# Transformer tower with attention, Fourier mixing and mixture-of-experts layers

A Trainium2 kernel in raw Bass, and a series of changes to it. Each change is traced through the code, then its result is given.

The kernel gives each engine its own instruction program and orders the programs only by semaphore counts. In the multi-head attention TensorE computes scores into PSUM, ScalarE writes their exponentials to `p_t`, TensorE weighs the values into `pv`, and VectorE divides the result into `o_all`, while the projections and row maxima of the next head run in between. Later stages mix rows by a Fourier transform, run a second attention, and run two expert layers of eight experts. In an expert layer `up` and `down` alternate on TensorE, ScalarE applies Gelu into one of two hidden buffers, VectorE adds each weighted tile to an accumulator, and SP reloads two sets of weight buffers. The semaphores `pv_done`, `o_ready`, `hidden_done`, `hidden_ready`, `expert_done`, `acc_ready` and `experts_loaded` carry these orders, with thresholds computed from the loop registers.

## The inputs

The reference program's inputs, by name, type and shape:

~~~text
x: int32 [2, 1024]
L0_tok_emb_table: float32 [16, 89]
L0_tok_proj_w: float32 [528, 39]
L0_tok_proj_b: float32 [39]
L0_attn_W_in: float32 [128, 1536]
L0_attn_b_in: float32 [1536]
L0_attn_W_out: float32 [512, 128]
L0_attn_b_out: float32 [128]
L0_ffn_pin_w: float32 [256, 128]
L0_ffn_pin_b: float32 [128]
L0_ffn_router_w: float32 [128, 8]
L0_ffn_router_b: float32 [8]
L0_ffn_w1: float32 [8, 128, 512]
L0_ffn_b1: float32 [8, 512]
L0_ffn_w2: float32 [8, 512, 128]
L0_ffn_b2: float32 [8, 128]
L0_ffn_pout_w: float32 [128, 256]
L0_ffn_pout_b: float32 [256]
L0_ffn_ln_g: float32 [128]
L0_ffn_ln_b: float32 [128]
L1_ffn_expert_weights: float32 [1024, 2]
L1_ffn_expert_indices: int32 [1024, 2]
L1_ffn_w1: float32 [8, 128, 512]
L1_ffn_w2: float32 [8, 512, 128]
~~~

## The kernel

This version passes the check below. Parts that the changes do not touch are left out, as marked.

~~~python
from contextlib import ExitStack
import numpy as np
import concourse.bass as bass
from concourse import mybir
P = 128
B, L, D = 2, 1024, 128
VOCAB, D_EMB, D_STFT = 16, 89, 39
N_FFT, N_FREQ, N_FRAMES = 64, 33, 17
NFR = B * N_FRAMES
H, DK = 8, 64
LN_EPS = 1e-5
TB = L // P
NT = B * TB
HALF = 512
SEL_K = 80
VOCAB_AT = 64
VW = 96
QK = DK + 1
NEG = -1.0e9
E, FF = 8, 512
FC = FF // P
RES = 8
M64 = L // 2 // RES
NYQ = B * RES * M64
NF = NYQ + B
FT = 9
FCH = NF // 3
C8 = float(np.sqrt(0.5))
POOL_CONSTS = 12
FOURIER_LOADS = 15
RING = (3, 4)
LOADS = (48, 32)
F32 = mybir.dt.float32
BF16 = mybir.dt.bfloat16
I32 = mybir.dt.int32
U32 = mybir.dt.uint32
ALU = mybir.AluOpType
ACT = mybir.ActivationFunctionType
AX = mybir.AxisListType
def max_chunks():
    return [(j, c, min(HALF, P * (j + 1) - HALF * c)) for j in range(TB) for c in range(2)
            if P * (j + 1) > HALF * c]
def score_chunks():
    out = []
    for half in range(2):
        for i in range(TB):
            first = max(P * i, HALF * half)
            if first < HALF * (half + 1):
                out.append((half, i, first, HALF * (half + 1) - first))
    return out
def tower(nc, a, out):
    m_chunks = max_chunks()
    s_chunks = score_chunks()
    NM, NS = len(m_chunks), len(s_chunks)
    s_first = [sum(c[3] for c in s_chunks[:n]) for n in range(NS + 1)]
    chunk_of = {(half, i): n for n, (half, i, _, _) in enumerate(s_chunks)}
    with ExitStack() as ctx:
        def sb(name, shape, dt=F32):
            return ctx.enter_context(nc.sbuf_tensor(name, shape, dt))
        def sem(name):
            return ctx.enter_context(nc.semaphore(name))
        bank = [ctx.enter_context(nc.psum_tensor(f"bank{i}", [P, HALF], F32)) for i in range(8)]
# ... lines 63 to 72 left out
        ARENA = 29184
        arena = sb("arena", [P, ARENA])
        def part(first, *shape, rows=slice(0, P)):
            n = int(np.prod(shape))
            assert first + n <= ARENA, (first, shape)
            view = arena[rows, first:first + n]
            if len(shape) == 2:
                view = view.rearrange("p (a b) -> p a b", b=shape[1])
            if len(shape) == 3:
                view = view.rearrange("p (a b c) -> p a b c", b=shape[1], c=shape[2])
            return view
# ... lines 84 to 245 left out
        comb_ready_a = sem("comb_ready_a")
        comb_ready_v = sem("comb_ready_v")
        unfold1 = sem("unfold1")
        unfold2 = sem("unfold2")
        unfold3 = sem("unfold3")
        ot_ready = sem("ot_ready")
        ot_norm = sem("ot_norm")
        ot_scaled = sem("ot_scaled")
        h2_ready = sem("h2_ready")
        experts_loaded = [[sem(f"experts_loaded{n}_{i}") for i in range(2)] for n in range(2)]
        hidden_done = [sem("hidden_done0"), sem("hidden_done1")]
        hidden_ready = [sem("hidden_ready0"), sem("hidden_ready1")]
        expert_done = [sem("expert_done0"), sem("expert_done1")]
        acc_ready = [sem("acc_ready0"), sem("acc_ready1")]
        z_ready = sem("z_ready")
        rows2_done = sem("rows2_done")
        rows2_used = sem("rows2_used")
        neg_max_ready = sem("neg_max_ready")
        max2_turned = sem("max2_turned")
# ... lines 265 to 272 left out
        def spectrum(copy, eng, b, ready):
            grouped = xf[:, :, 0:NYQ].rearrange("p c (g m) -> p c g m", m=M64)
            eng.wait_ge(spec_done, 4 * b + 1)
            copy(grouped[:, :, b * RES, :], bank[4 * b][:, 0:2 * M64].rearrange("p (c m) -> p c m", c=2)).then_inc(ready, 1)
            copy(grouped[:, :, b * RES + 4, :], bank[4 * b][:, 256:256 + 2 * M64].rearrange("p (c m) -> p c m", c=2)).then_inc(ready, 1)
            copy(xf[:, :, NYQ + b:NYQ + b + 1], bank[4 * b][:, 2 * M64:2 * M64 + 2].unsqueeze(2)).then_inc(ready, 1)
            for r in range(1, 4):
                eng.wait_ge(spec_done, 4 * b + r + 1)
                pair = grouped[:, :, b * RES + r:b * RES + 9 - r:8 - 2 * r, :]
                copy(pair, bank[4 * b + r][:, 0:4 * M64].rearrange("p (k c m) -> p c k m", k=2, c=2)).then_inc(ready, 1)
        block = ctx.enter_context(nc.Block())
        @block.sync
        def _(sp):
# ... lines 286 to 309 left out
            sp.dma_start(pout_w[:], a["pout_w"].rearrange("p (c d) -> p c d", d=D)).then_inc(fourier_loaded, 16)
            with sp.Fori(0, H - 1) as hd:
                sp.wait_ge(k_done, hd * 4 + 4)
                sp.dma_start(w_head[:], a["w_qk"][bass.ds(hd + 1, 1)].rearrange("o p n -> (o p) n")).then_inc(w_head_loaded, 16)
                sp.wait_ge(q_ready, hd * 4 + 4)
                sp.wait_ge(k_ready, hd * 4 + 4)
                sp.dma_start(b_head[:], a["b_qk"][bass.ds(hd + 1, 1)].rearrange("o p n -> (o p) n")).then_inc(w_head_loaded, 16)
            def load_expert(layer, e, i, bias):
                w1_from, w2_from = (a["w1_f"], a["w2_f"]) if layer == 0 else (a["w1_g"], a["w2_g"])
                sp.dma_start(w1[i][:], w1_from[bass.ds(e, 1)].rearrange("o d f -> (o d) f")).then_inc(experts_loaded[layer][i], 16)
                sp.dma_start(w2[i][:], w2_from[bass.ds(e, 1)].rearrange("o (c p) d -> (o p) c d", p=P)).then_inc(experts_loaded[layer][i], 16)
                if bias:
                    sp.dma_start(b1[i][:], a["b1_f"][bass.ds(e, 1)].rearrange("o p c -> (o p) c")).then_inc(experts_loaded[layer][i], 16)
            def buffers_read(layer, groups, tiles, e):
                sp.wait_ge(hidden_ready[layer], e * groups + groups)
                sp.wait_ge(expert_done[layer], e * tiles + tiles)
            for i in range(2):
                load_expert(0, i, i, True)
            with sp.Fori(0, E - 3, 2) as e:
                for i in range(2):
                    buffers_read(0, FC * 3, FT, e + i)
                    load_expert(0, e + i + 2, i, True)
            for i in range(2):
                buffers_read(0, FC * 3, FT, E - 2 + i)
                load_expert(1, i, i, False)
            sp.wait_ge(h3_ready, NT)
            sp.dma_start(out[L:, :].rearrange("(t p) d -> p t d", p=P), h[:, TB:, :]).then_inc(stored, 16)
            with sp.Fori(0, E - 3, 2) as e:
                for i in range(2):
                    buffers_read(1, FC * 2, TB, e + i)
                    load_expert(1, e + i + 2, i, False)
            sp.wait_ge(acc_ready[1], TB * (E + 1))
            sp.dma_start(out[0:L, :].rearrange("(t p) d -> p t d", p=P), acc_g).then_inc(stored, 16)
            sp.wait_ge(stored, 2 * 16)
        @block.gpsimd
        def _(pool):
# ... lines 346 to 361 left out
            def inverse_roots(n):
                b = n % B
                pool.wait_ge(var_ready, n + 1)
                tiles = slice(b * TB, (b + 1) * TB)
                pool.tensor_tensor(rstd[:, tiles], var_eps[:, tiles], minus_half[:, tiles], ALU.pow).then_inc(rstd_ready, 1)
            inverse_roots(0)
            inverse_roots(1)
            pool.wait_ge(ln_ready, NT)
            pool.wait_ge(attn_loaded, 6 * 16)
            pool.tensor_tensor(base[:], h[:], ln[:], ALU.add).then_inc(base_ready, 1)
            pool.wait_ge(base_ready, 1)
            pool.tensor_tensor(base[:], base[:], b_out[:].unsqueeze(1).broadcast_to([P, NT, D]), ALU.add).then_inc(base_ready, 1)
            def copy_values(hd, b):
                pool.tensor_copy(v_head[b][:, :, 0:DK], v_all[:, b * TB:(b + 1) * TB, bass.ds(hd * DK, DK)]).then_inc(v_head_ready, 1)
            def next_values(hd, b):
                pool.wait_ge(pv_done[1], hd * B + b)
                copy_values(hd + b, 1 - b)
            pool.wait_ge(v_ready, NT)
            copy_values(0, 0)
            with pool.Fori(0, H - 1) as hd:
                next_values(hd, 0)
                next_values(hd, 1)
            next_values(H - 1, 0)
            inverse_roots(2)
            inverse_roots(3)
# ... lines 387 to 392 left out
            pool.wait_ge(fourier_loaded, FOURIER_LOADS * 16)
            pool.tensor_tensor(base[:], h[:], ln[:], ALU.add).then_inc(base_f_ready, 1)
            pool.wait_ge(base_f_ready, 1)
            pool.tensor_tensor(base[:], base[:], ln_b[:].unsqueeze(1).broadcast_to([P, NT, D]), ALU.add).then_inc(base_f_ready, 1)
            inverse_roots(4)
            inverse_roots(5)
# ... lines 399 to 410 left out
        def _(act):
# ... lines 412 to 421 left out
            def features_down(n):
                for i in range(2):
                    act.wait_ge(turned, 2 * n + i + 1)
                    first = (n % B) * L + HALF * i
                    act.copy(ln_t[:, first:first + HALF], bank[4 + i][:]).then_inc(ln_t_ready, 1)
            features_down(0)
            features_down(1)
            def queries(hd, b):
                n = hd * B + b
                for c in range(2):
                    act.wait_ge(q_done, n * 2 + c + 1)
                    act.activation(q_t[b][0:QK, HALF * c:HALF * (c + 1)], pj[c][0:QK, :], ACT.Identity, bias=b_head[:, 0:1]).then_inc(q_ready, 1)
            def exp_head(hd, b, last=False):
                n = hd * B + b
                if not last:
                    queries(hd + b, 1 - b)
                for c, (half, i, first, width) in enumerate(s_chunks):
                    if c == 0 or s_chunks[c - 1][0] != half:
                        act.wait_ge(pv_done[half], n)
                    act.wait_ge(scores_done, n * NS + c + 1)
                    act.activation(p_t[:, s_first[c]:s_first[c] + width], st[c % 2][:, 0:width], ACT.Exp, scale=DK ** -0.5).then_inc(probs_ready, 1)
            act.wait_ge(attn_loaded, 6 * 16)
            act.wait_ge(pool_const, POOL_CONSTS)
            queries(0, 0)
            with act.Fori(0, H - 1) as hd:
                exp_head(hd, 0)
                exp_head(hd, 1)
            exp_head(H - 1, 0)
# ... lines 450 to 462 left out
            for i in range(3):
                act.wait_ge(wsel_turned, i + 1)
                n = min(4, FT - 4 * i) * P
                act.copy(wsel_t[:, 4 * i * P:4 * i * P + n], bank[4 + i][0:E, 0:n]).then_inc(wsel_t_ready, 1)
            def hidden(layer, e, i, groups, width):
                for g in range(groups[0]):
                    act.wait_ge(hidden_done[layer], e * groups[0] + g + 1)
                    c, k = g % FC, g // FC
                    to = (hid_f if layer == 0 else hid_g)[i][:, c, width * k:width * (k + 1)]
                    bias = {"bias": b1[i][:, c:c + 1]} if layer == 0 else {}
                    act.activation(to, bank[g % 2][:, 0:width], ACT.Gelu, **bias).then_inc(hidden_ready[layer], 1)
            def hidden_layer(layer, groups, width):
                hidden(layer, 0, 0, groups, width)
                with act.Fori(0, E - 3, 2) as e:
                    act.wait_ge(expert_done[layer], e * groups[1])
                    hidden(layer, e + 1, 1, groups, width)
                    act.wait_ge(expert_done[layer], e * groups[1] + groups[1])
                    hidden(layer, e + 2, 0, groups, width)
                act.wait_ge(expert_done[layer], (E - 2) * groups[1])
                hidden(layer, E - 1, 1, groups, width)
            hidden_layer(0, (FC * 3, FT), FCH)
            for i in range(3):
                act.wait_ge(moe_turned, i + 1)
                n = min(4 * P, NF - 4 * i * P)
                act.copy(moe_t[:, 4 * i * P:4 * i * P + n], bank[i][:, 0:n]).then_inc(moe_t_ready, 1)
            for i in range(2):
                act.wait_ge(inv_done, i + 1)
                act.copy(comb[:, 2 * i:2 * i + 2], bank[4 + i].rearrange("p (o b d) -> p o b d", o=2, b=B)).then_inc(comb_ready_a, 1)
            features_down(2)
# ... lines 492 to 499 left out
        def _(dve):
# ... lines 501 to 503 left out
            dve.wait_ge(squares, 4)
            dve.scalar_tensor_tensor(out=re_sq, in0=re_sq, scalar=1e-33, in1=im_sq, op0=ALU.max, op1=ALU.add).then_inc(power_ready, 1)
            dve.wait_ge(tok_loaded, 4 * 16)
            dve.wait_ge(enc_done, 1)
            dve.tensor_tensor(tok_tab[0:NFR, D_EMB:D], bank[4][0:NFR, 0:D_STFT], proj_b, ALU.add).then_inc(tab_ready, 1)
            def statistics(n, rows=h):
                b = n % B
                for t in range(b * TB, (b + 1) * TB):
                    dve.bn_stats(stats[:, t, :], rows[:, t, :]).then_inc(stats_done, 1)
                for i, t in enumerate(range(b * TB, (b + 1) * TB)):
                    dve.wait_ge(stats_done, TB * n + i + 1)
                    dve.bn_aggr(mv[:, t, :], stats[:, t, :]).then_inc(mean_done, 1)
                dve.wait_ge(mean_done, TB * (n + 1))
                tiles = slice(b * TB, (b + 1) * TB)
                dve.tensor_scalar(var_eps[:, tiles], mv[:, tiles, 1], LN_EPS, None, ALU.add).then_inc(var_ready, 1)
            def normalise(n, rows=h, to=ln, ready=ln_ready):
                b = n % B
                dve.wait_ge(rstd_ready, n + 1)
                for t in range(b * TB, (b + 1) * TB):
                    dve.tensor_scalar(to[:, t, :], rows[:, t, :], mv[:, t, 0:1], rstd[:, t:t + 1], ALU.subtract, ALU.mult).then_inc(ready, 1)
            dve.wait_ge(h_ready, 2)
            statistics(0)
# ... lines 526 to 532 left out
            for t in range(NT):
                dve.wait_ge(v_done, t + 1)
                dve.tensor_tensor(v_all[:, t, :], bank[t % 4][:], b_v, ALU.add).then_inc(v_ready, 1)
            def keys(hd, b):
                n = hd * B + b
                for c in range(2):
                    dve.wait_ge(k_done, n * 2 + c + 1)
                    dve.tensor_scalar(k_t[b][0:QK, HALF * c:HALF * (c + 1)], pj[c][0:QK, :], b_head[:, 1:2], None, ALU.add).then_inc(k_ready, 1)
            def maxima(hd, b):
                n = hd * B + b
                for m, (j, c, width) in enumerate(m_chunks):
                    dve.wait_ge(rows_done, n * NM + m + 1)
                    if j < 4:
                        to = max_pad[:, j, DK:QK]
                    else:
                        to = max_part[:, 2 * (j - 4) + c:2 * (j - 4) + c + 1]
                    dve.tensor_reduce(to, sm[m % 2][:, 0:width], AX.X, ALU.max, negate=True).then_inc(rows_used, 1)
                dve.wait_ge(rows_used, n * NM + NM)
                pairs = max_part[:].rearrange("p (j c) -> p j c", c=2)
                dve.tensor_tensor(max_pad[:, 4:TB, DK:QK], pairs[:, :, 0:1], pairs[:, :, 1:2], ALU.min).then_inc(max_ready, 1)
            def max_rows(hd, b):
                n = hd * B + b
                for c in range(2):
                    dve.wait_ge(max_turned, n * 2 + c + 1)
                    dve.tensor_copy(q_t[b][DK:QK, HALF * c:HALF * (c + 1)], pj[c][DK:QK, :]).then_inc(max_row_ready, 1)
            def divide(hd, b, half):
                n = hd * B + b
                dve.wait_ge(pv_done[half], n + 1)
                got = pv[half][:, 0:4 * VW].rearrange("p (t w) -> p t w", w=VW)
                scale = o_scale[:, 4 * half:4 * half + 4].unsqueeze(2)
                dve.reciprocal(scale, got[:, :, DK:QK]).then_inc(den_ready[half], 1)
                dve.wait_ge(den_ready[half], n + 1)
                to = o_all[:, b * TB + 4 * half:b * TB + 4 * half + 4, bass.ds(hd * DK, DK)]
                dve.tensor_tensor(to, got[:, :, 0:DK], scale.broadcast_to([P, 4, DK]), ALU.mult).then_inc(o_ready[half], 1)
            def vector_head(hd, b, last=False):
                if not last:
                    keys(hd + b, 1 - b)
                divide(hd, b, 0)
                if not last:
                    maxima(hd + b, 1 - b)
                    max_rows(hd + b, 1 - b)
                divide(hd, b, 1)
            dve.wait_ge(pool_const, POOL_CONSTS)
            keys(0, 0)
            maxima(0, 0)
            max_rows(0, 0)
            with dve.Fori(0, H - 1) as hd:
                vector_head(hd, 0)
                vector_head(hd, 1)
            vector_head(H - 1, 0)
            vector_head(H - 1, 1, last=True)
            dve.wait_ge(base_ready, 2)
            for i in range(4):
                dve.wait_ge(out_done, 4 * i + 4)
                dve.tensor_tensor(h[:, 4 * i:4 * i + 4, :], bank[4 + i].rearrange("p (t d) -> p t d", d=D), base[:, 4 * i:4 * i + 4, :], ALU.add).then_inc(h_ready, 1)
            dve.wait_ge(h_ready, 6)
            statistics(2)
# ... lines 590 to 594 left out
            x8 = ln[:].rearrange("p (b j) d -> p b j d", b=B)
            dve.tensor_tensor(sum4, x8[:, :, 0:4], x8[:, :, 4:8], ALU.add).then_inc(fold1, 1)
            dve.tensor_tensor(dif4, x8[:, :, 0:4], x8[:, :, 4:8], ALU.subtract).then_inc(fold1, 1)
            dve.wait_ge(fold1, 2)
            dve.tensor_tensor(ev2, sum4[:, :, 0:2], sum4[:, :, 2:4], ALU.add).then_inc(fold2, 1)
            dve.tensor_tensor(od2, sum4[:, :, 0:2], sum4[:, :, 2:4], ALU.subtract).then_inc(fold2, 1)
            dve.tensor_tensor(dd, dif4[:, :, 1], dif4[:, :, 3], ALU.subtract).then_inc(fold2, 1)
            dve.tensor_tensor(gg, dif4[:, :, 1], dif4[:, :, 3], ALU.add).then_inc(fold2, 1)
            dve.wait_ge(fold2, 4)
            dve.tensor_tensor(y[:, 0], ev2[:, :, 0], ev2[:, :, 1], ALU.add).then_inc(y_ready, 1)
            dve.tensor_tensor(y[:, 1], ev2[:, :, 0], ev2[:, :, 1], ALU.subtract).then_inc(y_ready, 1)
            for i, (pair, sign, rest) in enumerate(((dd, C8, 0), (dd, -C8, 0), (gg, C8, 2), (gg, -C8, 2))):
                dve.scalar_tensor_tensor(out=y[:, 2 + i], in0=pair, scalar=sign, in1=dif4[:, :, rest], op0=ALU.mult, op1=ALU.add).then_inc(y_ready, 1)
            spectrum(dve.tensor_copy, dve, 1, spec_ready_v)
            dve.wait_ge(fourier_loaded, FOURIER_LOADS * 16)
            dve.wait_ge(router_done, 1)
            dve.tensor_tensor(logits[:], bank[3][:, 0:FT * E].rearrange("p (t e) -> p t e", e=E), router_b[:].unsqueeze(1).broadcast_to([P, FT, E]), ALU.add).then_inc(logits_ready, 1)
            dve.wait_ge(logits_ready, 1)
            for t in range(FT):
# ... lines 614 to 620 left out
            dve.wait_ge(odds_ready, 1)
            dve.tensor_scalar(odds1[:], odds[:], 1.0, None, ALU.add).then_inc(route, 1)
            dve.wait_ge(route, 2)
            dve.reciprocal(share[:, :, 0:1], odds1[:]).then_inc(route, 1)
            dve.wait_ge(route, 3)
            dve.tensor_tensor(share[:, :, 1:2], odds[:], share[:, :, 0:1], ALU.mult).then_inc(route, 1)
            dve.wait_ge(route, 4)
            def weights_of(chosen, shares, nt, to, sig, first, ready):
                numbers = expert_no[:].unsqueeze(1).broadcast_to([P, nt, E])
                for k in range(2):
                    dve.tensor_tensor(pick[k][:, 0:nt], numbers, chosen[:, :, k:k + 1].broadcast_to([P, nt, E]), ALU.is_equal).then_inc(sig, 1)
                for k in range(2):
                    dve.wait_ge(sig, first + k + 1)
                    dve.tensor_tensor(pick[k][:, 0:nt], pick[k][:, 0:nt], shares[:, :, k:k + 1].broadcast_to([P, nt, E]), ALU.mult).then_inc(sig, 1)
                dve.wait_ge(sig, first + 4)
                dve.tensor_tensor(to[:], pick[0][:, 0:nt], pick[1][:, 0:nt], ALU.add).then_inc(ready, 1)
            weights_of(choice[:], share[:], FT, wsel_f, route, 4, wsel_ready)
            for t in range(FT):
                dve.wait_ge(bias_done, t + 1)
                dve.tensor_copy(acc_f[:, t, :], bank[t % 2][:, 0:D]).then_inc(acc_ready[0], 1)
            def accumulate(layer, e, nt, acc, wsel):
                for t in range(nt):
                    rows = 2 if layer == 0 and t == FT - 1 else P
                    dve.wait_ge(acc_ready[layer], e * nt + t + 1)
                    dve.wait_ge(expert_done[layer], e * nt + t + 1)
                    dve.scalar_tensor_tensor(out=acc[0:rows, t, :], in0=bank[2 + t % RING[layer]][0:rows, 0:D], scalar=wsel[0:rows, t, bass.ds(e, 1)], in1=acc[0:rows, t, :], op0=ALU.mult, op1=ALU.add).then_inc(acc_ready[layer], 1)
            dve.wait_ge(wsel_ready, 1)
            with dve.Fori(0, E) as e:
                accumulate(0, e, FT, acc_f, wsel_f)
            for i in range(4):
                dve.wait_ge(of_done, i + 1)
                for k in range(2):
                    which = 0 if i == 0 and k == 0 else 1
                    dve.tensor_tensor(of[:, 2 * i + k], bank[i][:, 256 * k:256 * (k + 1)].rearrange("p (b d) -> p b d", b=B), pout_b[:, which, :].unsqueeze(1).broadcast_to([P, B, D]), ALU.add).then_inc(of_ready, 1)
            for i in range(2, 4):
                dve.wait_ge(inv_done, i + 1)
# ... lines 657 to 669 left out
            for j, (even, odd, scale) in enumerate(((e0, d0, 1.0), (e1, d1, C8), (e2, d2, 1.0), (e3, d3, -C8))):
                dve.scalar_tensor_tensor(out=o8[:, :, j], in0=odd, scalar=scale, in1=even, op0=ALU.mult, op1=ALU.add).then_inc(ot_ready, 1)
                dve.scalar_tensor_tensor(out=o8[:, :, j + 4], in0=odd, scalar=-scale, in1=even, op0=ALU.mult, op1=ALU.add).then_inc(ot_ready, 1)
            dve.wait_ge(ot_ready, 8)
            statistics(4, ot)
# ... lines 675 to 677 left out
            dve.wait_ge(ot_norm, NT)
            dve.tensor_tensor(ot, ot, ln_g[:].unsqueeze(1).broadcast_to([P, NT, D]), ALU.mult).then_inc(ot_scaled, 1)
            dve.wait_ge(ot_scaled, 1)
            dve.wait_ge(base_f_ready, 2)
            dve.tensor_tensor(h[:], ot, base[:], ALU.add).then_inc(h2_ready, 1)
            dve.wait_ge(h2_ready, 1)
            statistics(6)
# ... lines 685 to 687 left out
            for b in range(B):
# ... lines 689 to 696 left out
                for j in range(TB):
# ... lines 698 to 700 left out
                    dve.wait_ge(den2_ready, t + 1)
                    dve.scalar_tensor_tensor(out=h[:, t, :], in0=bank[4 + j % 2][:, 0:D], scalar=den2[:, t:t + 1], in1=h[:, t, :], op0=ALU.mult, op1=ALU.add).then_inc(h3_ready, 1)
            dve.wait_ge(h3_ready, NT)
            statistics(8)
# ... lines 705 to 708 left out
            for t in range(TB):
                dve.tensor_copy(acc_g[:, t, :], h[:, t, :]).then_inc(acc_ready[1], 1)
            dve.wait_ge(wsel_ready, 2)
            with dve.Fori(0, E) as e:
                accumulate(1, e, TB, acc_g, wsel_g)
        @block.tensor
        def _(pe):
# ... lines 716 to 730 left out
            def turn_rows(n, batch):
                for i in range(2):
                    if n >= 1:
                        pe.wait_ge(ln_t_ready, 2 * n + i - 1)
                    for k in range(4):
                        t = (n % B) * TB + 4 * i + k
                        pe.wait_ge(ln_ready, TB * batch + 4 * i + k + 1)
                        mm = pe.transpose(bank[4 + i][:, P * k:P * (k + 1)], ln[:, t, :], ident[:])
                    mm.then_inc(turned, 1)
# ... lines 740 to 743 left out
            for t in range(NT):
# ... lines 745 to 747 left out
                pe.matmul(bank[t % 4][:], ln_t[:, P * t:P * (t + 1)], w_v, start=True, stop=True).then_inc(v_done, 1)
            def project_q(hd, b, first=False):
                n = hd * B + b
                for c in range(2):
                    if not first:
                        pe.wait_ge(max_row_ready, n * 2 + c - 1)
                    pe.matmul(pj[c][0:QK, :], w_head[:, 0:QK], ln_t[:, b * L + HALF * c:b * L + HALF * (c + 1)], start=True, stop=True).then_inc(q_done, 1)
            def project_k(hd, b, c):
                n = hd * B + b
                pe.wait_ge(q_ready, n * 2 + c + 1)
                pe.matmul(pj[c][0:QK, :], w_head[:, QK:2 * QK], ln_t[:, b * L + HALF * c:b * L + HALF * (c + 1)], start=True, stop=True).then_inc(k_done, 1)
            def score_rows(hd, b, m, first=False):
                n = hd * B + b
                j, c, width = m_chunks[m]
                if m == 0:
                    pe.wait_ge(k_ready, n * 2 + 2)
                if m >= 2 or not first:
                    pe.wait_ge(rows_used, n * NM + m - 1)
                to = sm[m % 2]
                on_diag = P * j < HALF * c + width and P * j >= HALF * c
                mm = pe.matmul(to[:, 0:width], q_t[b][:, P * j:P * (j + 1)], k_t[b][:, HALF * c:HALF * c + width], start=True, stop=not on_diag)
                if on_diag:
                    mm = pe.matmul(to[:, width - P:width], ident_b[:], mask_b[:], start=False, stop=True)
                mm.then_inc(rows_done, 1)
            def turn_maxima(hd, b, c):
                n = hd * B + b
                pe.wait_ge(max_ready, n + 1)
                for k in range(4):
                    mm = pe.transpose(pj[c][0:QK, P * k:P * (k + 1)], max_pad[:, 4 * c + k, :], ident[:])
                mm.then_inc(max_turned, 1)
            def scores(hd, b, c):
                n = hd * B + b
                half, i, first, width = s_chunks[c]
                if c == 0 or s_chunks[c - 1][0] != half:
                    pe.wait_ge(max_row_ready, n * 2 + half + 1)
                if c >= 2:
                    pe.wait_ge(probs_ready, n * NS + c - 1)
                mm = pe.matmul(st[c % 2][:, 0:width], k_t[b][:, P * i:P * (i + 1)], q_t[b][:, first:first + width], start=True, stop=first != P * i)
                if first == P * i:
                    mm = pe.matmul(st[c % 2][:, 0:P], mask_b[:], ident_b[:], start=False, stop=True)
                mm.then_inc(scores_done, 1)
            def weigh(hd, b, j):
                n = hd * B + b
                half = j // 4
                if j == 0:
                    pe.wait_ge(v_head_ready, n + 1)
                if j % 4 == 0:
                    pe.wait_ge(o_ready[half], n)
                c = chunk_of[half, j]
                pe.wait_ge(probs_ready, n * NS + c + 1)
                for i in range(j + 1):
                    c = chunk_of[half, i]
                    at = s_first[c] + P * j - s_chunks[c][2]
                    mm = pe.matmul(pv[half][:, VW * (j % 4):VW * (j % 4 + 1)], p_t[:, at:at + P], v_head[b][:, i, :], start=(i == 0), stop=(i == j))
                if j % 4 == 3:
                    mm.then_inc(pv_done[half], 1)
            def tensor_head(hd, b, last=False):
                nh, nb = hd + b, 1 - b
                if not last:
                    if b == 1:
                        pe.wait_ge(w_head_loaded, nh * 32 + 32)
                    project_q(nh, nb)
                scores(hd, b, 0)
                scores(hd, b, 1)
                if not last:
                    project_k(nh, nb, 0)
                scores(hd, b, 2)
                if not last:
                    project_k(nh, nb, 1)
                scores(hd, b, 3)
                scores(hd, b, 4)
                weigh(hd, b, 0)
                weigh(hd, b, 1)
                scores(hd, b, 5)
                weigh(hd, b, 2)
                scores(hd, b, 6)
                weigh(hd, b, 3)
                rows = 0
                for c in range(7, NS):
                    scores(hd, b, c)
                    share = 3 if c < 9 else 2
                    if not last:
                        for m in range(rows, rows + share):
                            score_rows(nh, nb, m)
                    rows += share
                weigh(hd, b, 4)
                weigh(hd, b, 5)
                if not last:
                    turn_maxima(nh, nb, 0)
                weigh(hd, b, 6)
                if not last:
                    turn_maxima(nh, nb, 1)
                weigh(hd, b, 7)
            pe.wait_ge(w_head_loaded, 32)
            pe.wait_ge(v_ready, NT)
            pe.wait_ge(pool_const, POOL_CONSTS)
            pe.wait_ge(consts_b, 2)
            project_q(0, 0, first=True)
            for c in range(2):
                project_k(0, 0, c)
            for m in range(NM):
                score_rows(0, 0, m, first=True)
            for c in range(2):
                turn_maxima(0, 0, c)
            with pe.Fori(0, H - 1) as hd:
                tensor_head(hd, 0)
                tensor_head(hd, 1)
            tensor_head(H - 1, 0)
            tensor_head(H - 1, 1, last=True)
            def turn_heads(t):
                pe.wait_ge(o_ready[(t % TB) // 4], (H - 1) * B + t // TB + 1)
                if t >= 2:
                    pe.wait_ge(o_t_ready, t - 1)
                for k in range(4):
                    mm = pe.transpose(bank[t % 2][:, P * k:P * (k + 1)], o_all[:, t, P * k:P * (k + 1)], ident[:])
                mm.then_inc(o_turned, 1)
            turn_heads(0)
            for t in range(NT):
                if t + 1 < NT:
                    turn_heads(t + 1)
# ... lines 868 to 874 left out
            for b in range(B):
                pe.matmul(bank[4 * b][:, 0:130], y[:, 0, b, :], fwd_single[:, 0:130], start=True, stop=True)
                pe.matmul(bank[4 * b][:, 256:384], y[:, 1, b, :], fwd_single[:, 130:258], start=True, stop=True).then_inc(spec_done, 1)
                for r, (re, im) in enumerate(((y[:, 2, b], y[:, 4, b]), (od2[:, b, 0], od2[:, b, 1]), (y[:, 3, b], y[:, 5, b]))):
                    pe.matmul(bank[4 * b + 1 + r][:, 0:256], re, fwd_pair[:, 2 * r, :], start=True, stop=False)
                    pe.matmul(bank[4 * b + 1 + r][:, 0:256], im, fwd_pair[:, 2 * r + 1, :], start=False, stop=True).then_inc(spec_done, 1)
            pe.wait_ge(spec_ready_a, 6)
            pe.wait_ge(spec_ready_v, 6)
            for i in range(3):
                cols = slice(FCH * i, FCH * (i + 1))
                pe.matmul(bank[i][:, 0:FCH], pin_w[:, 0, :], xf[:, 0, cols], start=True, stop=False)
                pe.matmul(bank[i][:, 0:FCH], pin_w[:, 1, :], xf[:, 1, cols], start=False, stop=True).then_inc(pin_done, 1)
            pe.wait_ge(h_t_ready, 3)
            pe.wait_ge(pad_cleared, 3)
# ... lines 889 to 896 left out
            pe.wait_ge(wsel_t_ready, 3)
            for t in range(FT):
                if t >= 2:
                    pe.wait_ge(acc_ready[0], t - 1)
                pe.matmul(bank[t % 2][:, 0:D], wsel_t[:, P * t:P * (t + 1)], b2[:], start=True, stop=True).then_inc(bias_done, 1)
            pe.wait_ge(acc_ready[0], FT)
            def up(layer, e, i, g, ng, width, x_t, first=False):
                c, k = g % FC, g // FC
                if g == 0:
                    pe.wait_ge(experts_loaded[layer][i], e * (LOADS[layer] // 2) + (2 - i) * (LOADS[layer] // 2))
                if g >= 2 or not first:
                    pe.wait_ge(hidden_ready[layer], e * ng + g - 1)
                pe.matmul(bank[g % 2][:, 0:width], w1[i][:, P * c:P * (c + 1)], x_t[:, width * k:width * (k + 1)], start=True, stop=True).then_inc(hidden_done[layer], 1)
            def down(layer, e, i, t, ng, nt):
                if t == 0:
                    pe.wait_ge(hidden_ready[layer], e * ng + ng)
                pe.wait_ge(acc_ready[layer], e * nt + nt + t + 1 - RING[layer])
                hid = (hid_f if layer == 0 else hid_g)[i]
                rows = 2 if layer == 0 and t == FT - 1 else P
                for c in range(FC):
                    mm = pe.matmul(bank[2 + t % RING[layer]][0:rows, 0:D], hid[:, c, P * t:P * t + rows], w2[i][:, c, :], start=(c == 0), stop=(c == FC - 1))
                mm.then_inc(expert_done[layer], 1)
            def experts(layer, ng, nt, width, x_t):
                def step(e, i, last=False):
                    for g in range(max(ng, nt)):
                        if g < ng and not last:
                            up(layer, e + 1, 1 - i, g, ng, width, x_t)
                        if g < nt:
                            down(layer, e, i, g, ng, nt)
                for g in range(ng):
                    up(layer, 0, 0, g, ng, width, x_t, first=True)
                with pe.Fori(0, E - 3, 2) as e:
                    step(e, 0)
                    step(e + 1, 1)
                step(E - 2, 0)
                step(E - 1, 1, last=True)
            experts(0, FC * 3, FT, FCH, h_t)
            pe.wait_ge(acc_ready[0], FT * (E + 1))
            for t in range(FT):
                rows = 2 if t == FT - 1 else P
# ... lines 937 to 961 left out
            def score_rows2(b, m):
                if m >= 2 or b:
                    pe.wait_ge(rows2_used, b * 2 * TB + m - 1)
                first = b * L
                pe.matmul(bank[2 + m % 2][:], ln_t[:, first + P * (m // 2):first + P * (m // 2 + 1)], ln_t[:, first + HALF * (m % 2):first + HALF * (m % 2 + 1)], start=True, stop=True).then_inc(rows2_done, 1)
            def turn_maxima2(b):
                pe.wait_ge(neg_max_ready, b + 1)
                for c in range(2):
                    for k in range(4):
                        mm = pe.transpose(bank[6 + c][0:1, P * k:P * (k + 1)], neg_max[:, 4 * c + k, :], ident[:])
                    mm.then_inc(max2_turned, 1)
            def scores2(b, c):
                half, i = c // TB, c % TB
                pe.wait_ge(neg_row_ready, 2 * b + half + 1)
                if c >= 2 or b:
                    pe.wait_ge(probs2_ready, b * 2 * TB + c - 1)
                first = b * L
                pe.matmul(bank[c % 2][:], ln_t[:, first + P * i:first + P * (i + 1)], ln_t[:, first + HALF * half:first + HALF * (half + 1)], start=True, stop=False)
                pe.matmul(bank[c % 2][:], ones_b[:], neg_row[:, HALF * half:HALF * (half + 1)], start=False, stop=True).then_inc(scores2_done, 1)
            def weigh2(b, j):
                t = b * TB + j
                pe.wait_ge(probs2_ready, b * 2 * TB + TB * (j // 4 + 1))
                pe.wait_ge(z_ready, 2 * (b + 1))
                if j >= 2 or b:
                    pe.wait_ge(h3_ready, t - 1)
                for i in range(TB):
                    mm = pe.matmul(bank[4 + j % 2][:, 0:D + 1], p_2[b][:, i, P * j:P * (j + 1)], z_one[:, b * TB + i, 0:D + 1], start=(i == 0), stop=(i == TB - 1))
                mm.then_inc(pv2_done, 1)
# ... lines 990 to 1000 left out
            pe.wait_ge(ln_t_ready, 10)
            pe.wait_ge(acc_ready[1], TB)
            experts(1, FC * 2, TB, HALF, ln_t)
def frame_tables():
    w = np.arange(N_FFT)
    window = 0.5 - 0.5 * np.cos(2 * np.pi * w / N_FFT)
    angle = 2 * np.pi * np.outer(w, np.arange(N_FREQ)) / N_FFT
    return np.stack([window[:, None] * np.cos(angle), window[:, None] * -np.sin(angle)], 1).astype(np.float32)
# ... lines 1009 to 1024 left out
    def part_a(r):
        top, low = weight(r) * cos(r), -weight(r) * sin(r)
        if r == 0:
            low[:, 0] = nyq[:, 0]
        return np.concatenate([top, low], 1).T
    def part_b(r, sign):
        return sign * np.concatenate([weight(r) * sin(r), weight(r) * cos(r)], 1).T
# ... lines 1032 to 1036 left out
def constants():
# ... lines 1038 to 1042 left out
    return {
        "fwd_single": single, "fwd_pair": pair, "inverse": inv,
        "expert_no": np.tile(np.arange(E, dtype=np.float32), (P, 1)),
        "vocab_row": np.tile(np.arange(VOCAB, dtype=np.float32), (N_FFT, 1)),
# ... lines 1047 to 1052 left out
def layouts(x):
# ... lines 1054 to 1066 left out
    rows = lambda v: np.tile(np.asarray(v).reshape(1, -1), (P, 1))
    real, imag = np.asarray(x["L0_ffn_pout_b"]).reshape(2, D)
    pout_b = np.stack([np.stack([real] * (M64 + 1) + [imag] * (M64 - 1)), np.stack([real] * M64 + [imag] * M64)], 1)
    return {
        "ids_frames": c(frames),
        "ids_bcast": np.tile(ids.reshape(1, -1), (VOCAB, 1)),
# ... lines 1073 to 1090 left out
def kernel(**inputs):
    import concourse.bacc as bacc
    from concourse.bass_utils import run_bass_kernel_spmd
    nc = bacc.Bacc("TRN2", target_bir_lowering=False, num_devices=1)
    arrays = {k: np.ascontiguousarray(v) for k, v in (layouts(inputs) | constants()).items()}
    aps = {k: nc.dram_tensor("in_" + k, v.shape, mybir.dt.from_np(v.dtype), kind="ExternalInput").ap() for k, v in arrays.items()}
    out = nc.dram_tensor("hidden", (B * L, D), F32, kind="ExternalOutput").ap()
    tower(nc, aps, out)
    got = run_bass_kernel_spmd(nc, [{"in_" + k: v for k, v in arrays.items()}], core_ids=[0])
    return got.results[0]["hidden"].reshape(B, L, D)
~~~

## The check

Each version is built for the chip and then run in the instruction-level simulator with its race detector on. The run must end, and the outputs must be finite and agree with the reference within bounds. A version can fail by a data race (a PSUM bank conflict among them), a semaphore race, a deadlock, NaN or inf, wrong values, a read of memory that it has not written, or a refusal by the build. The simulator fills memory that was never written with NaN and refuses most reads of bytes that still belong to an earlier tile.

## Change 1, to the kernel above

~~~diff
--- before.py
+++ after.py
@@ -473,13 +473,11 @@
                     act.activation(to, bank[g % 2][:, 0:width], ACT.Gelu, **bias).then_inc(hidden_ready[layer], 1)
             def hidden_layer(layer, groups, width):
                 hidden(layer, 0, 0, groups, width)
+                hidden(layer, 1, 1, groups, width)
                 with act.Fori(0, E - 3, 2) as e:
-                    act.wait_ge(expert_done[layer], e * groups[1])
-                    hidden(layer, e + 1, 1, groups, width)
-                    act.wait_ge(expert_done[layer], e * groups[1] + groups[1])
-                    hidden(layer, e + 2, 0, groups, width)
-                act.wait_ge(expert_done[layer], (E - 2) * groups[1])
-                hidden(layer, E - 1, 1, groups, width)
+                    for i in range(2):
+                        act.wait_ge(expert_done[layer], (e + i) * groups[1] + groups[1])
+                        hidden(layer, e + i + 2, i, groups, width)
             hidden_layer(0, (FC * 3, FT), FCH)
             for i in range(3):
                 act.wait_ge(moe_turned, i + 1)
~~~

The change has ScalarE compute the hidden groups of experts 0 and 1 before the `Fori`, whose two steps each wait on `expert_done` and compute the expert two ahead. Two things are to be checked: whether every write of a `hid_f` or `hid_g` buffer follows the last `down` read of that buffer's previous expert, and whether ScalarE still takes the groups in the order in which `up` counts `hidden_done`.

`Fori(0, E - 3, 2)` runs e = 0, 2, 4. Experts 0 and 1 are the layer's first users of buffers 0 and 1. After them `hidden(layer, e + i + 2, i, groups, width)` rewrites buffer i, which held expert e + i. `down` adds one to `expert_done` per tile, so `(e + i) * groups[1] + groups[1]` counts experts 0 to e + i. Expert 7, at e = 4 and i = 1, needs 6 * 9 = 54 in layer 0, which includes expert 5. The increment sits on the tile's last matmul, and matmuls complete in program order, so the old contents have been read.

ScalarE takes experts 0, 1, then 2 to 7, each with groups 0 upward. TensorE issues `up` for expert 0, then for expert e + 1 inside `step(e, i)`, so `e * groups[0] + g + 1` counts the same sequence.

The wait for expert e needs `step` of expert e, which uses hidden groups of experts e and e + 1 only. ScalarE has both queued ahead of that wait, so no circle forms.

Verdict: it passes the check.

Result: the version passed the check.

## Change 2, on top of change 1

~~~diff
--- before.py
+++ after.py
@@ -374,7 +374,7 @@
             def copy_values(hd, b):
                 pool.tensor_copy(v_head[b][:, :, 0:DK], v_all[:, b * TB:(b + 1) * TB, bass.ds(hd * DK, DK)]).then_inc(v_head_ready, 1)
             def next_values(hd, b):
-                pool.wait_ge(pv_done[1], hd * B + b)
+                pool.wait_ge(pv_done[1], hd * B + b + 1)
                 copy_values(hd + b, 1 - b)
             pool.wait_ge(v_ready, NT)
             copy_values(0, 0)
@@ -555,7 +555,7 @@
                     dve.tensor_copy(q_t[b][DK:QK, HALF * c:HALF * (c + 1)], pj[c][DK:QK, :]).then_inc(max_row_ready, 1)
             def divide(hd, b, half):
                 n = hd * B + b
-                dve.wait_ge(pv_done[half], n + 1)
+                dve.wait_ge(pv_done[half], n + 2)
                 got = pv[half][:, 0:4 * VW].rearrange("p (t w) -> p t w", w=VW)
                 scale = o_scale[:, 4 * half:4 * half + 4].unsqueeze(2)
                 dve.reciprocal(scale, got[:, :, DK:QK]).then_inc(den_ready[half], 1)
@@ -570,6 +570,8 @@
                     maxima(hd + b, 1 - b)
                     max_rows(hd + b, 1 - b)
                 divide(hd, b, 1)
+            for half in range(2):
+                dve.memset(o_scale[:, 4 * half:4 * half + 4], 1.0).then_inc(o_ready[half], 1)
             dve.wait_ge(pool_const, POOL_CONSTS)
             keys(0, 0)
             maxima(0, 0)
@@ -767,11 +769,13 @@
                 if on_diag:
                     mm = pe.matmul(to[:, width - P:width], ident_b[:], mask_b[:], start=False, stop=True)
                 mm.then_inc(rows_done, 1)
-            def turn_maxima(hd, b, c):
+            def turn_maxima(hd, b, c, first=False):
                 n = hd * B + b
                 pe.wait_ge(max_ready, n + 1)
                 for k in range(4):
                     mm = pe.transpose(pj[c][0:QK, P * k:P * (k + 1)], max_pad[:, 4 * c + k, :], ident[:])
+                    if first and k == 0:
+                        mm.then_inc(pv_done[c], 1)
                 mm.then_inc(max_turned, 1)
             def scores(hd, b, c):
                 n = hd * B + b
@@ -790,7 +794,7 @@
                 if j == 0:
                     pe.wait_ge(v_head_ready, n + 1)
                 if j % 4 == 0:
-                    pe.wait_ge(o_ready[half], n)
+                    pe.wait_ge(o_ready[half], n + 1)
                 c = chunk_of[half, j]
                 pe.wait_ge(probs_ready, n * NS + c + 1)
                 for i in range(j + 1):
@@ -846,14 +850,14 @@
             for m in range(NM):
                 score_rows(0, 0, m, first=True)
             for c in range(2):
-                turn_maxima(0, 0, c)
+                turn_maxima(0, 0, c, first=True)
             with pe.Fori(0, H - 1) as hd:
                 tensor_head(hd, 0)
                 tensor_head(hd, 1)
             tensor_head(H - 1, 0)
             tensor_head(H - 1, 1, last=True)
             def turn_heads(t):
-                pe.wait_ge(o_ready[(t % TB) // 4], (H - 1) * B + t // TB + 1)
+                pe.wait_ge(o_ready[(t % TB) // 4], (H - 1) * B + t // TB + 2)
                 if t >= 2:
                     pe.wait_ge(o_t_ready, t - 1)
                 for k in range(4):
~~~

The change adds one early increment to each `pv_done` and `o_ready` semaphore and raises by one the thresholds in `next_values`, `divide`, `weigh` and `turn_heads`. Two things are to be checked: whether `exp_head`, whose `pv_done` threshold stays at `n`, writes `p_t` only after the previous head's `weigh` has read it, and whether the early increments arrive without any engine waiting in a circle.

`pv_done[half]` receives one increment from `turn_maxima(0, 0, c, first=True)` and one per weighed head, so `act.wait_ge(pv_done[half], n)` vouches only for heads 0 to n - 2. Every exponential also stands behind `act.wait_ge(scores_done, n * NS + c + 1)`. TensorE issues head n's `scores` after `weigh(hd, b, 7)` of head n - 1, and the Trainium skill's TensorE page says that matmuls complete in program order. Head n - 1's reads of `p_t` are therefore over.

The memsets precede `keys(0, 0)` on VectorE. The early transposes need `max_ready` 1 from `maxima(0, 0)`, which stands ahead of every `divide`. `copy_values(0, 0)` precedes every `next_values`, and head 0's `weigh` finds `o_ready` at 1.

Each raised threshold then matches its raised count: `divide` at n + 2 means n + 1 heads weighed, `weigh` at n + 1 means n heads divided, and `next_values` at `hd * B + b + 1` means that heads up to the target buffer's last reader are weighed. `turn_heads` asks for 16 and 17, the memset plus 15 and 16 divisions.

Verdict: it passes the check.

Result: the version passed the check.

## Change 3, on top of change 2

~~~diff
--- before.py
+++ after.py
@@ -473,11 +473,13 @@
                     act.activation(to, bank[g % 2][:, 0:width], ACT.Gelu, **bias).then_inc(hidden_ready[layer], 1)
             def hidden_layer(layer, groups, width):
                 hidden(layer, 0, 0, groups, width)
-                hidden(layer, 1, 1, groups, width)
                 with act.Fori(0, E - 3, 2) as e:
-                    for i in range(2):
-                        act.wait_ge(expert_done[layer], (e + i) * groups[1] + groups[1])
-                        hidden(layer, e + i + 2, i, groups, width)
+                    act.wait_ge(expert_done[layer], e * groups[1])
+                    hidden(layer, e + 1, 1, groups, width)
+                    act.wait_ge(expert_done[layer], e * groups[1] + groups[1])
+                    hidden(layer, e + 2, 0, groups, width)
+                act.wait_ge(expert_done[layer], (E - 2) * groups[1])
+                hidden(layer, E - 1, 1, groups, width)
             hidden_layer(0, (FC * 3, FT), FCH)
             for i in range(3):
                 act.wait_ge(moe_turned, i + 1)
~~~

The change moves expert 1's hidden groups into ScalarE's `Fori` and the last expert's behind it, with an `expert_done` wait ahead of each. Two things are to be checked: whether each `hid_f` or `hid_g` buffer is rewritten only after `down` has read its previous expert, and whether each `expert_done` threshold can be reached by `down` steps that need no later hidden group.

`Fori(0, E - 3, 2)` runs e = 0, 2, 4. Expert e + 1 goes to buffer 1, which held expert e - 1, behind `e * groups[1]`, the count of experts 0 to e - 1; at e = 0 this is the layer's first use of the buffer. Expert e + 2 goes to buffer 0, which held expert e, behind `e * groups[1] + groups[1]`. Expert 7 waits for `(E - 2) * groups[1]`, 54 in layer 0, which includes expert 5. `down` increments on a tile's last matmul and matmuls complete in program order, so each count is a finished read.

All three waits have one form: the groups of expert k wait for (k - 1) * `groups[1]`, experts 0 to k - 2. On TensorE, `step` for expert k - 2 interleaves its `down` with `up` of expert k - 1. The former needs `hidden_ready` through expert k - 2, the latter some groups of expert k - 1.

ScalarE has issued every group through expert k - 1 before it waits for expert k. Each threshold is reached from earlier groups alone.

Verdict: it passes the check.

Result: the version passed the check.

## Change 4, to the kernel above

~~~diff
--- before.py
+++ after.py
@@ -910,7 +910,7 @@
             def down(layer, e, i, t, ng, nt):
                 if t == 0:
                     pe.wait_ge(hidden_ready[layer], e * ng + ng)
-                pe.wait_ge(acc_ready[layer], e * nt + nt + t + 1 - RING[layer])
+                pe.wait_ge(acc_ready[layer], e * nt + nt + t - 1)
                 hid = (hid_f if layer == 0 else hid_g)[i]
                 rows = 2 if layer == 0 and t == FT - 1 else P
                 for c in range(FC):
~~~

The change replaces the `RING`-dependent `acc_ready` threshold in `down` with `e * nt + nt + t - 1`, leaving the bank choice by `RING` unchanged. Two things are to be checked: whether the new threshold covers the last `accumulate` read of the bank that `down` is about to write in both layers, and whether VectorE can reach it from `down` steps already issued.

`acc_ready[layer]` takes nt increments from the initial copies and then one per accumulation. With G = e * nt + t, the threshold nt + G - 1 means that accumulations 0 to G - 2 are done. Layer 0 uses three banks and nt = 9, a multiple of three, so the previous user of the bank is G - 3, across experts as well: expert 1's tile 0 follows expert 0's tile 6. Layer 1 uses four banks and nt = 8, so there it is G - 4. Both lie below G - 2, so the bank has been read before `down` writes it.

Accumulation G - 2 waits for `expert_done` G - 1, which `down` number G - 2 supplies, and for `acc_ready` G - 1, the same tile's earlier sum. TensorE has issued `down` numbers G - 2 and G - 1 ahead of number G, and neither needs a later one.

At G = 0 and G = 1 the thresholds are nt - 1 and nt. `pe.wait_ge(acc_ready[0], FT)` and `pe.wait_ge(acc_ready[1], TB)` already guarantee both.

Verdict: it passes the check.

Result: the version passed the check.

## Change 5, on top of change 2

~~~diff
--- before.py
+++ after.py
@@ -374,7 +374,7 @@
             def copy_values(hd, b):
                 pool.tensor_copy(v_head[b][:, :, 0:DK], v_all[:, b * TB:(b + 1) * TB, bass.ds(hd * DK, DK)]).then_inc(v_head_ready, 1)
             def next_values(hd, b):
-                pool.wait_ge(pv_done[1], hd * B + b + 1)
+                pool.wait_ge(pv_done[1], hd * B + b)
                 copy_values(hd + b, 1 - b)
             pool.wait_ge(v_ready, NT)
             copy_values(0, 0)
@@ -437,7 +437,7 @@
                     queries(hd + b, 1 - b)
                 for c, (half, i, first, width) in enumerate(s_chunks):
                     if c == 0 or s_chunks[c - 1][0] != half:
-                        act.wait_ge(pv_done[half], n)
+                        act.wait_ge(pv_done[half], n + 1)
                     act.wait_ge(scores_done, n * NS + c + 1)
                     act.activation(p_t[:, s_first[c]:s_first[c] + width], st[c % 2][:, 0:width], ACT.Exp, scale=DK ** -0.5).then_inc(probs_ready, 1)
             act.wait_ge(attn_loaded, 6 * 16)
~~~

The change lowers the `pv_done[1]` threshold in `next_values` by one and raises the `pv_done[half]` threshold in `exp_head` by one. Two things are to be checked: whether `exp_head` can pass its waits for the first head and thereafter writes `p_t` only after `weigh` has read it, and whether `copy_values` overwrites a `v_head` buffer only after the last `weigh` that reads it.

`pv_done[half]` receives one increment from `turn_maxima(0, 0, c, first=True)` and one per weighed head. `exp_head` for head 0 needs 1, and those transposes wait on `max_ready` from `maxima(0, 0)`, not on an exponential. At head n the count n + 1 stands for heads 0 to n - 1, so their part of `p_t` has been read.

In `next_values` let n = `hd * B + b`. The copy puts head n + 1's values into `v_head[1 - b]`, last read by head n - 1, but threshold n vouches only for heads 0 to n - 2. At n = 1 the early transpose alone meets it. TensorE issues that transpose before any `weigh` has waited on `v_head_ready`, so it does not even follow `copy_values(0, 0)`.

The Trainium skill's GPSIMD page says that consecutive Pool instructions are no barrier between the Q7 cores, and no wait orders head 2's write of `v_head[0]` after head 0's write. On the chip each Q7 core takes its own partitions in turn, but head 0's `weigh` can still read head 2's values.

Verdict: it fails with a data race.

Result: the version failed with a data race.

~~~text
RaceCondition: Single-core race (core 0)
WRITE(arena) without proper synchronization with prior op WRITE(arena) which is Pool instruction #22, but this WRITE is only synchronized with Pool instructions through #20.
Prior Instruction I-257 :  PL TensorCopy wait:S[v_ready]>=16 out=[dt.float32@arena_set+20992:[[29184, 128], [96, 8], [1, 64]]] in=[dt.float32@arena_set:[[29184, 128], [512, 8], [1, 64]]]  update:S[v_head_ready]++1
Current Instruction I-278 :  PL TensorCopy out=[dt.float32@arena_set+20992:[[29184, 128], [96, 8], [1, 64]]] in=[dt.float32@arena_set:R[Pool_tmp_285][[29184, 128], [512, 8], [1, 64]]]  update:S[v_head_ready]++1
~~~

## Change 6, on top of change 2

~~~diff
--- before.py
+++ after.py
@@ -437,7 +437,7 @@
                     queries(hd + b, 1 - b)
                 for c, (half, i, first, width) in enumerate(s_chunks):
                     if c == 0 or s_chunks[c - 1][0] != half:
-                        act.wait_ge(pv_done[half], n)
+                        act.wait_ge(pv_done[half], n + 1)
                     act.wait_ge(scores_done, n * NS + c + 1)
                     act.activation(p_t[:, s_first[c]:s_first[c] + width], st[c % 2][:, 0:width], ACT.Exp, scale=DK ** -0.5).then_inc(probs_ready, 1)
             act.wait_ge(attn_loaded, 6 * 16)
~~~

The change raises the `pv_done[half]` threshold in `exp_head` from `n` to `n + 1`. Two things are to be checked: whether each `pv_done` semaphore reaches that count, from the first head on, without needing an exponential that `exp_head` has yet to produce, and whether that count means that `weigh` has finished reading the previous head's part of `p_t`.

`pv_done[0]` and `pv_done[1]` each receive one increment from `turn_maxima(0, 0, c, first=True)` and one per head from `weigh` at j = 3 or j = 7. Head 0 needs 1. The two transposes wait on `max_ready`, fed by `maxima(0, 0)` from `score_rows`, which rest on `queries(0, 0)` and `keys(0, 0)`. ScalarE issues `queries(0, 0)` ahead of `exp_head`, so no exponential is involved. Head n needs the early increment and heads 0 to n - 1, whose `weigh` uses exponentials that ScalarE issued earlier. Within head n - 1, TensorE also needs head n's queries for `project_k`, and those open `exp_head` of head n - 1.

Half 0 holds chunks 0 to 3, columns 0 to 1279 of `p_t`, read only by j = 0 to 3. Half 1 holds chunks 4 to 11, columns 1280 to 4607, read only by j = 4 to 7. The increment sits on the last matmul of j = 3 or j = 7, and matmuls complete in program order. A count of n + 1 therefore means that head n - 1 has been read from that half.

Verdict: it passes the check.

Result: the version passed the check.

## Change 7, on top of change 2

~~~diff
--- before.py
+++ after.py
@@ -437,7 +437,7 @@
                     queries(hd + b, 1 - b)
                 for c, (half, i, first, width) in enumerate(s_chunks):
                     if c == 0 or s_chunks[c - 1][0] != half:
-                        act.wait_ge(pv_done[half], n)
+                        act.wait_ge(pv_done[half], n + 1)
                     act.wait_ge(scores_done, n * NS + c + 1)
                     act.activation(p_t[:, s_first[c]:s_first[c] + width], st[c % 2][:, 0:width], ACT.Exp, scale=DK ** -0.5).then_inc(probs_ready, 1)
             act.wait_ge(attn_loaded, 6 * 16)
@@ -473,11 +473,13 @@
                     act.activation(to, bank[g % 2][:, 0:width], ACT.Gelu, **bias).then_inc(hidden_ready[layer], 1)
             def hidden_layer(layer, groups, width):
                 hidden(layer, 0, 0, groups, width)
-                hidden(layer, 1, 1, groups, width)
                 with act.Fori(0, E - 3, 2) as e:
-                    for i in range(2):
-                        act.wait_ge(expert_done[layer], (e + i) * groups[1] + groups[1])
-                        hidden(layer, e + i + 2, i, groups, width)
+                    act.wait_ge(expert_done[layer], e * groups[1])
+                    hidden(layer, e + 1, 1, groups, width)
+                    act.wait_ge(expert_done[layer], e * groups[1] + groups[1])
+                    hidden(layer, e + 2, 0, groups, width)
+                act.wait_ge(expert_done[layer], (E - 2) * groups[1])
+                hidden(layer, E - 1, 1, groups, width)
             hidden_layer(0, (FC * 3, FT), FCH)
             for i in range(3):
                 act.wait_ge(moe_turned, i + 1)
~~~

The change raises the `pv_done[half]` threshold in `exp_head` by one and moves expert 1's hidden groups into ScalarE's `Fori` and the last expert's behind it. Two things are to be checked: whether `exp_head` can pass its `pv_done` waits at every head, the first included, and whether each `hid_f` or `hid_g` buffer is rewritten only after `down` has read its previous expert.

`pv_done[half]` starts with one increment from `turn_maxima(0, 0, c, first=True)`. TensorE issues these transposes ahead of `tensor_head(hd, 0)`, and they need `max_ready` from `maxima(0, 0)`, whose chain uses `queries(0, 0)` but no exponential. Head 0 thus finds its count of 1. Head n needs n + 1, the early increment plus heads 0 to n - 1, all weighed from exponentials queued before. Head n's queries, which TensorE wants during head n - 1, open the preceding `exp_head` call.

In `hidden_layer` the loop takes e = 0, 2, 4. Expert e + 1 enters buffer 1 behind `e * groups[1]`, which covers that buffer's previous expert e - 1. Expert e + 2 enters buffer 0 behind `e * groups[1] + groups[1]`, which covers expert e. Expert 7 waits for six experts, so expert 5 has been read. `down` increments on each tile's last matmul, and matmuls complete in program order.

Each of these counts comes from a `step` that uses hidden groups up to the expert just before the one about to be written. ScalarE has issued those already, so the waits end.

Verdict: it passes the check.

Result: the version passed the check.
